# A change to a kernel

A Trainium2 kernel in raw Bass. Each change is traced through the code before it is run; then its result is given, and at the end why.

## The inputs

From the reference program:

~~~python
kernel_name = 'mk_adaln_d1_jaxref_r4_c97d4c'
~~~

The reference program's inputs, by name, type and shape:

~~~text
L0_attn_x: float32 [2, 2048, 256]
L0_attn_rms_mix_w: float32 [256]
L0_attn_rms_ffn_w: float32 [256]
L0_attn_Wg: float32 [256, 256]
L0_attn_bg: float32 [256]
L0_attn_Wv: float32 [256, 256]
L0_attn_bv: float32 [256]
L0_attn_Wd: float32 [256, 256]
L0_attn_bd: float32 [256]
L0_attn_W_gate: float32 [768, 256]
L0_attn_W_up: float32 [768, 256]
L0_attn_W_out: float32 [256, 768]
L0_ffn_router_w: float32 [256, 8]
L0_ffn_w1: float32 [8, 256, 704]
L0_ffn_v1: float32 [8, 256, 704]
L0_ffn_w2: float32 [8, 704, 256]
L0_ffn_bias: float32 [256]
L0_c: float32 [2, 256]
L0_wmod: float32 [256, 1536]
~~~

## The kernel

This version passes the check below. Parts that the changes do not touch are left out, as marked.

~~~python
from contextlib import ExitStack
import numpy as np
import concourse.bass as bass
from concourse import mybir
P = 128
B, S, D = 2, 2048, 256
T = B * S
KD = D // P
BLK = 512
TPB = BLK // P
NBLK = T // BLK
FA = 768
KFA = FA // P
E, F, TOPK = 8, 704, 2
KF = -(-F // P)
F_LAST = F - (KF - 1) * P
FH = F // 2
# ... lines 18 to 22 left out
W13, W2 = KD * 2 * F, KF * D
EXPW = W13 + W2
# ... lines 25 to 34 left out
V_BIAS, V_MIX, V_FFN, V_N = 0, 3 * KD, 4 * KD, 5 * KD
TAB_EXPERT, TAB_ROW, TAB_BUF, TAB_SPLIT, TAB_LOAD, TAB_N = 0, 1, 2, 3, 4, 5
M_S1, M_A1, M_S2, M_A2, M_GBB, M_N = 0, 1, 2, 3, 4, 5
# ... lines 38 to 51 left out
class Block512:
# ... lines 53 to 57 left out
    def near(self, d):
        return Block512(self.n + d, self.turn)
# ... lines 60 to 69 left out
def adaln_moe_kernel(nc, x, gvd_t, gu_t, out_t, vecs, cond_t, wmod, bias, router, w13, w2, consts, out):
# ... lines 71 to 81 left out
    with ctx:
        def sem(name):
            return ctx.enter_context(nc.semaphore(name))
# ... lines 85 to 89 left out
        gates = at("gates", [P, B, 2, D], F32)
# ... lines 91 to 110 left out
        gu_hi, gu_lo = (at(f"gu_{s}", [P, KD, 2 * FA], F32R) for s in ("hi", "lo"))
        out_hi, out_lo = (at(f"out_{s}", [P, KFA, D], F32R) for s in ("hi", "lo"))
        hid_at = place[0]
        hid_hi, hid_lo = (at(f"hid_{s}", [P, KFA, BLK], F32R) for s in ("hi", "lo"))
        gu_raw = at("gu_raw", [P, KD, 2 * FA], F32, hid_at)
        wmod_sb = at("wmod_sb", [P, KD, 6 * D], F32, hid_at + KD * 2 * FA * 4)
        out_raw = at("out_raw", [P, KFA * D], F32, base + KD * 3 * D * 4)
# ... lines 118 to 120 left out
        mod = at("mod", [P, B, M_N, D], F32)
# ... lines 122 to 125 left out
        g_raw = at("g_raw", [P, B * 2 * D], F32, place[0])
# ... lines 127 to 135 left out
        ct_rep = at("ct_rep", [P, KD * B, P], F32, place[0])
# ... lines 137 to 139 left out
        vec = at("vec", [P, V_N], F32)
        rw_sb = at("rw_sb", [P, KD, E], F32)
        bias_row = at("bias_row", [P, D], F32)
# ... lines 143 to 196 left out
        ps = ctx.enter_context(nc.psum_tensor("ps", [P, 8, BLK], F32))
        tp = [ps[:, RING, :], ps[:, RING + 1, :]]
        rt = ps[:, RING + 2, :]
# ... lines 200 to 203 left out
        xf = x.rearrange("b s d -> (b s) d")
        consts_in, mod_in, raw_in = sem("consts_in"), sem("mod_in"), [sem(f"raw_in{n}") for n in range(3)]
# ... lines 206 to 212 stand in the diff
        xh, h_scaled, h_ready = sem("xh"), sem("h_scaled"), sem("h_ready")
        ssq_r, ms_r, rms_r, xn_r = sem("ssq_r"), sem("ms_r"), sem("rms_r"), sem("xn_r")
        xnT_t, xnT_h, xnT_l = sem("xnT_t"), sem("xnT_h"), sem("xnT_l")
        gvd_mm, gvd_act = sem("gvd_mm"), sem("gvd_act")
        xs_r, dec_r, scanned, carried = sem("xs_r"), sem("dec_r"), sem("scanned"), sem("carried")
        sT_t, xa_r = sem("sT_t"), sem("xa_r")
        ssq2_r, ms2_r, rms2_r, xn2_r = sem("ssq2_r"), sem("ms2_r"), sem("rms2_r"), sem("xn2_r")
        xn2T_t, xn2T_h, xn2T_l = sem("xn2T_t"), sem("xn2T_h"), sem("xn2T_l")
        gu_mm = sem("gu_mm")
        sig_r, gg_r, hf_r, hid_h, hid_l = (sem(n) for n in ("sig_r", "gg_r", "hf_r", "hid_h", "hid_l"))
        out_mm, xo_r = sem("out_mm"), sem("xo_r")
        x_again_in = sem("x_again_in")
        xg_r, x1_r = sem("xg_r"), sem("x1_r")
        bn2, aggr2, var_eps2, rstd2_r = sem("bn2"), sem("aggr2"), sem("var_eps2"), sem("rstd2_r")
        xh2, h2_scaled, h2_ready = sem("xh2"), sem("h2_scaled"), sem("h2_ready")
        base_r, base_out = sem("base_r"), sem("base_out")
        hT_t, hT_c = sem("hT_t"), sem("hT_c")
        logit_mm, z_r, exp_r, rank_mm = sem("logit_mm"), sem("z_r"), sem("exp_r"), sem("rank_mm")
        route, chosen_r, slots_r = sem("route"), sem("chosen_r"), sem("slots_r")
        scattered = [sem("scattered0"), sem("scattered1")]
        total_mm, tabs, tab_t = sem("total_mm"), sem("tabs"), sem("tab_t")
        TABS = 13
        slot_steps = sem("slot_steps")
        counted, pads_out = sem("counted"), sem("pads_out")
        freed = {"gvd": (gvd_act, 3 * KD), "out": (xo_r, 2)}
        def bank(kind, q, k):
            return ps[:, ring[kind, q.n, k][0], :]
        def wait_bank(eng, kind, q, k):
# ... lines 241 to 244 left out
            lq = q.near(ln - q.n)
# ... lines 246 to 249 left out
        def load_expert(eng, e, buf):
            def halves(ap):
                return ap if isinstance(e, int) else ap.rearrange("e a b -> (e a) b")
            o = buf * EXPW if isinstance(buf, int) else buf
            a = w13[e] if isinstance(e, int) else halves(w13)[bass.ds(e * D, D), :]
            b = w2[e] if isinstance(e, int) else halves(w2)[bass.ds(e * F, F), :]
            eng.dma_start(raw[:, bass.ds(o, W13)].rearrange("p (k n) -> p k n", k=KD),
                          a.rearrange("(k p) n -> p k n", p=P)).then_inc(raw_loaded, 16)
            eng.dma_start(raw[:, bass.ds(o + W13, W2 - D)].rearrange("p (k n) -> p k n", k=KF - 1),
                          b[0:(KF - 1) * P, :].rearrange("(k p) n -> p k n", p=P)).then_inc(raw_loaded, 16)
# ... lines 260 to 265 stand in the diff
            for r in range(-1, 3):
                step(r, None)
# ... lines 268 to 272 left out
        with nc.Block() as block:
            @block.sync
            def _(sp):
                def load_x(q):
                    if q.n >= 1:
                        sp.wait_ge(xh, q.v)
                    sp.dma_start(x_sb[:], xf[bass.ds(q.half * BLK + q.par * S, BLK), :]
                                 .rearrange("(i p) d -> p i d", p=P)).then_inc(x_in, 16)
                def load_x_again(q):
                    if q.n >= 1:
                        sp.wait_ge(base_out, q.v * 16)
                    sp.dma_start(x_again[:], xf[bass.ds(q.half * BLK + q.par * S, BLK), :]
                                 .rearrange("(i p) d -> p i d", p=P)).then_inc(x_again_in, 16)
                sp.dma_start(ct[:], cond_t).then_inc(mod_in, 16)
                sp.dma_start(wmod_sb[:], wmod.rearrange("(k p) n -> p k n", p=P)).then_inc(mod_in, 16)
                sp.dma_start(cn[:], consts).then_inc(consts_in, 16)
                sp.dma_start(vec[:], vecs).then_inc(consts_in, 16)
                sp.dma_start(bias_row[:], bias.partition_broadcast(P)).then_inc(consts_in, 16)
                sp.dma_start(rw_sb[:], router).then_inc(consts_in, 16)
                load_x(Block512(0))
                sp.dma_start(gvd_raw[:], gvd_t.rearrange("(k p) n -> p k n", p=P)).then_inc(raw_in[0], 16)
                sp.dma_start(gu_raw[:], gu_t.rearrange("(k p) n -> p k n", p=P)).then_inc(raw_in[1], 16)
                sp.dma_start(out_raw[:].rearrange("p (k n) -> p k n", k=KFA),
                             out_t.rearrange("(k p) n -> p k n", p=P)).then_inc(raw_in[2], 16)
                def step(r, turn):
                    q = Block512(r, turn)
# ... lines 299 to 305 stand in the diff
                body(step, sp)
                sp.wait_ge(counted, 1)
                for e in range(E):
                    n = sp.value_load(counts_i[0:1, e:e + 1], min_val=0, max_val=T)
                    sp.dma_start(routed[bass.ds(n + e * REGION, P), :], pad_rows[:]).then_inc(pads_out, 16)
                sp.wait_ge(base_out, NBLK * 16)
                sp.wait_ge(pads_out, E * 16)
            @block.tensor
            def _(pe):
                def three(dst, a_hi, a_lo, b_hi, b_lo, first, last):
                    pe.matmul(dst, a_hi, b_hi, start=first, stop=False)
                    pe.matmul(dst, a_lo, b_hi, start=False, stop=False)
# ... lines 318 to 329 stand in the diff
                        if q.n >= 4:
                            pe.wait_ge(hT_c, (q.v - 4) * KD + c + 1)
# ... lines 332 to 335 left out
                        for i in range(TPB):
                            mm = pe.transpose(tp[c][:, i * P:(i + 1) * P], xn_sb[:, i, c * P:(c + 1) * P], ident)
                        mm.then_inc(xnT_t, 1)
                def gvd(q, units):
                    for n in units:
# ... lines 341 to 345 left out
                        for k in range(KD):
                            mm = three(bank("gvd", q, n), gvd_hi[:, k, w], gvd_lo[:, k, w],
                                       xnT_hi[:, k, :], xnT_lo[:, k, :], k == 0, k == KD - 1)
                        mm.then_inc(gvd_mm, 1)
                def state_transposes(q):
                    pe.wait_ge(carried, (q.v + 1) * KD)
                    for u in range(2):
# ... lines 353 to 356 left out
                        for i in range(2):
                            for c in range(KD):
                                t = (2 * u + i) * P
                                mm = pe.transpose(tp[u][:, i * D + c * P:i * D + (c + 1) * P],
                                                  sg_sb[:, c, t:t + P], ident)
                        mm.then_inc(sT_t, 1)
                def xn2_transposes(q):
                    pe.wait_ge(xn2_r, q.v + 1)
                    for c in range(KD):
                        pe.wait_ge(xa_r, q.v * 2 + c + 1)
                        for i in range(TPB):
                            mm = pe.transpose(tp[c][:, i * P:(i + 1) * P], xn_sb[:, i, c * P:(c + 1) * P], ident)
                        mm.then_inc(xn2T_t, 1)
                def gate_up(q, m):
                    if m == 0:
                        pe.wait_ge(xn2T_l, (q.v + 1) * KD)
                    for j in range(2):
# ... lines 374 to 376 left out
                        for k in range(KD):
                            mm = three(bank("gu", q, n), gu_hi[:, k, w], gu_lo[:, k, w],
                                       xn2T_hi[:, k, :], xn2T_lo[:, k, :], k == 0, k == KD - 1)
                        mm.then_inc(gu_mm, 1)
                def ffn_out(q, u):
# ... lines 382 to 384 left out
                    for i in range(2):
                        t = slice((2 * u + i) * P, (2 * u + i + 1) * P)
                        for k in range(KFA):
                            mm = three(bank("out", q, u)[:, i * D:(i + 1) * D], hid_hi[:, k, t], hid_lo[:, k, t],
                                       out_hi[:, k, :], out_lo[:, k, :], k == 0, k == KFA - 1)
                    mm.then_inc(out_mm, 1)
                def h2_transposes(q):
                    pe.wait_ge(h2_ready, q.v + 1)
                    for c in range(KD):
# ... lines 394 to 397 left out
                        for i in range(TPB):
                            mm = pe.transpose(tp[c][:, i * P:(i + 1) * P], rows[:, q.par, i, c * P:(c + 1) * P], ident)
                        mm.then_inc(hT_t, 1)
                def router_logits(q):
                    pe.wait_ge(hT_c, (q.v + 1) * KD)
                    pe.wait_ge(slots_r, q.v + 1)
                    for i in range(TPB):
                        for k in range(KD):
                            mm = pe.matmul(logits[:, i, :], hT_sb[:, k, i * P:(i + 1) * P], rw_sb[:, k, :],
                                           start=(k == 0), stop=(k == KD - 1))
                    mm.then_inc(logit_mm, 1)
                def rank_tokens(q):
                    pe.wait_ge(chosen_r, q.v + 1)
                    for i in range(TPB):
# ... lines 412 to 414 left out
                        mm = pe.matmul(ranks[:, i, :], ones[:], seen_b[:], start=False, stop=True)
                    mm.then_inc(rank_mm, 1)
                def step(r, turn):
# ... lines 418 to 425 stand in the diff
                        h2_transposes(routing)
                    if 0 <= r < NBLK:
                        gvd(q, [1, 2])
                    if r >= 3:
                        router_logits(routing)
                    if 0 <= r < NBLK:
# ... lines 432 to 438 stand in the diff
                    if r >= 3:
                        rank_tokens(routing)
# ... lines 441 to 447 stand in the diff
                        if m == 4 and 0 <= r < NBLK:
# ... lines 449 to 451 left out
                pe.wait_ge(consts_in, 64)
# ... lines 453 to 457 left out
            @block.scalar
# ... lines 459 to 478 stand in the diff
                        a = act.activation(squares[:, i, :], src[:, i, :], ACT.Square, scale=D ** -0.5, accum_out=dst[:, i:i + 1])
# ... lines 480 to 484 left out
                def xn(q):
# ... lines 486 to 490 left out
                    for i in range(TPB):
                        a = act.activation(xn_sb[:, i, :], h_sb[:, q.par, i, :], ACT.Copy, scale=rms[:, i:i + 1])
                    a.then_inc(xn_r, 1)
                def store_base(q):
                    act.wait_ge(base_r, q.v + 1)
                    act.dma_start(out[bass.ds(q.half * BLK + q.par * S, BLK), :]
                                  .rearrange("(i p) d -> p i d", p=P), x_again[:]).then_inc(base_out, 16)
                def xn_hi(q):
                    for c in range(KD):
# ... lines 500 to 502 left out
                        act.activation(xnT_hi[:, c, :], tp[c], ACT.Copy).then_inc(xnT_h, 1)
                def gvd_activations(q, units):
                    for n in units:
# ... lines 506 to 512 left out
                        act.activation(dst[:, c, :], bank("gvd", q, n), (ACT.Sigmoid, ACT.Tanh, ACT.Sigmoid)[kind],
                                       bias=vec[:, V_BIAS + kind * KD + c:V_BIAS + kind * KD + c + 1]).then_inc(gvd_act, 1)
# ... lines 515 to 524 left out
                def xn2_hi(q):
                    for c in range(KD):
# ... lines 527 to 529 left out
                        act.activation(xn2T_hi[:, c, :], tp[c], ACT.Copy).then_inc(xn2T_h, 1)
# ... lines 531 to 535 left out
                def hidden_hi(q, m):
# ... lines 537 to 539 left out
                    act.activation(hid_hi[:, m, :], hf_sb[:, m % 2, :], ACT.Copy).then_inc(hid_h, 1)
                def h2_copy(q):
                    for c in range(KD):
# ... lines 543 to 545 left out
                        act.activation(hT_sb[:, c, :], tp[c], ACT.Copy).then_inc(hT_c, 1)
                def router_exp(q):
                    act.wait_ge(z_r, q.v + 1)
                    act.activation(ee[:], zz[:], ACT.Exp).then_inc(exp_r, 1)
                def step(r, turn):
# ... lines 551 to 556 stand in the diff
                        gvd_activations(q, [0])
                    if r >= 3:
# ... lines 559 to 565 left out
                    if gvd_on:
                        gvd_activations(q, [3, 4, 5])
# ... lines 568 to 577 stand in the diff
                            gate_sigmoid(ffn, m)
                        if m == 1 and gvd_on:
# ... lines 580 to 590 left out
            def _(v):
# ... lines 592 to 607 left out
                v.wait_ge(consts_in, 64)
                v.tensor_copy(tri[:], cn[:, C_TRI:C_TRI + P])
                v.tensor_copy(tok_f[:].rearrange("p b i -> p (b i)"), cn[:, C_TOK:C_TOK + B * TPB]).then_inc(small_ready, 1)
                v.wait_ge(small_ready, 2)
                v.tensor_copy(pad_rows[:, ROW - 1:ROW], cn[:, C_PAD:C_PAD + 1]).then_inc(small_ready, 1)
                v.wait_ge(cond_sig, 1)
                v.tensor_tensor(ct_sig[:], ct[:], ct_sig[:], ALU.mult).then_inc(cond_act, 1)
# ... lines 615 to 657 stand in the diff
                    v.wait_ge(bn, (q.v + 1) * TPB)
                    v.memset(turn_mark[:], 0.0)
# ... lines 660 to 662 left out
                def front_centre(q):
                    v.wait_ge(x_in, (q.v + 1) * 16)
                    layer_norm_stats(q, x_sb, stats, mv, bn, aggr)
                    for i in range(TPB):
                        a = v.scalar_tensor_tensor(h_sb[:, q.par, i, :], x_sb[:, i, :], mv[:, i, 0:1],
                                                   mod[:, q.par, M_A1, :], ALU.subtract, ALU.mult)
                    a.then_inc(xh, 1)
                def front_scale(q):
                    v.wait_ge(rstd_r, q.v + 1)
                    v.wait_ge(xh, q.v + 1)
                    for i in range(TPB):
                        a = v.scalar_tensor_tensor(h_sb[:, q.par, i, :], h_sb[:, q.par, i, :], rstd[:, i:i + 1],
                                                   mod[:, q.par, M_S1, :], ALU.mult, ALU.add)
                    a.then_inc(h_ready, 1)
                def xn_lo(q):
                    for c in range(KD):
                        v.wait_ge(xnT_h, q.v * KD + c + 1)
                        v.tensor_tensor(xnT_lo[:, c, :], tp[c], f32(xnT_hi[:, c, :]), ALU.subtract).then_inc(xnT_l, 1)
                def scan(q, c):
                    v.wait_ge(gvd_act, q.v * 3 * KD + 3 * c + 3)
                    v.tensor_scalar(dec_sb[:, c, :], dec_sb[:, c, :], 0.998, 0.001, ALU.mult, ALU.add).then_inc(dec_r, 1)
# ... lines 684 to 687 left out
                    v.tensor_tensor_scan(sg_sb[:, c, :], dec_sb[:, c, :], tv_sb[:, c, :], carry[:, q.par, c:c + 1],
                                         ALU.mult, ALU.add).then_inc(scanned, 1)
                def keep_last(q):
                    for c in range(KD):
                        v.wait_ge(scanned, q.v * KD + c + 1)
                        v.tensor_copy(carry[:, q.par, c:c + 1], sg_sb[:, c, BLK - 1:BLK]).then_inc(carried, 1)
                def add_state(q):
                    for u in range(2):
                        v.wait_ge(sT_t, q.v * 2 + u + 1)
                        t = slice(2 * u, 2 * u + 2)
                        v.tensor_tensor(xa_sb[:, q.par, t, :], tp[u].rearrange("p (i d) -> p i d", d=D),
                                        h_sb[:, q.par, t, :], ALU.add).then_inc(xa_r, 1)
                def xn2_lo(q):
                    for c in range(KD):
                        v.wait_ge(xn2T_h, q.v * KD + c + 1)
                        v.tensor_tensor(xn2T_lo[:, c, :], tp[c], f32(xn2T_hi[:, c, :]), ALU.subtract).then_inc(xn2T_l, 1)
                def hidden(q, m):
                    v.wait_ge(sig_r, q.v * KFA + m + 1)
                    v.tensor_tensor(gg_sb[:, m % 2, :], bank("gu", q, 2 * m), sig_sb[:, m % 2, :], ALU.mult).then_inc(gg_r, 1)
# ... lines 707 to 710 left out
                    v.tensor_tensor(hf_sb[:, m % 2, :], bank("gu", q, 2 * m + 1), gg_sb[:, m % 2, :], ALU.mult).then_inc(hf_r, 1)
# ... lines 712 to 718 left out
                def gate_xo(q):
                    v.wait_ge(xo_r, (q.v + 1) * 2)
                    v.tensor_tensor(xo_sb[:], xo_sb[:], gates[:, q.par, 0, :].unsqueeze(1).to_broadcast([P, TPB, D]),
                                    ALU.mult).then_inc(xg_r, 1)
# ... lines 723 to 738 left out
                def softmax_start(q):
# ... lines 740 to 742 left out
                    v.tensor_tensor(zz[:], logits, mx[:].unsqueeze(2).to_broadcast([P, TPB, E]), ALU.subtract).then_inc(z_r, 1)
                def top2(q):
# ... lines 745 to 761 left out
                    link(v.tensor_tensor(chosen[:], hot[:, 0], hot[:, 1], ALU.add))
                    link(v.tensor_copy(chosen_b[:], chosen[:]))
                    v.tensor_tensor(rows[:, q.par, :, D:D + E], chosen[:], pp[:], ALU.mult).then_inc(chosen_r, 1)
                SLOT = 5
                def slots(q):
                    v.wait_ge(rank_mm, q.v + 1)
                    link = chain(slot_steps, q.v * SLOT)
                    link(v.tensor_tensor(pos[:], ranks, cn[:, C_OFF:C_OFF + E].unsqueeze(1).to_broadcast([P, TPB, E]), ALU.add))
                    for k in range(2):
                        i = v.tensor_tensor(pos_k[:, k], pos[:], hot[:, k], ALU.mult)
                    link(i)
                    link(v.tensor_reduce(slot_f[:], pos_k[:], AX.X, ALU.add))
                    v.wait_ge(scattered[q.par], q.half * 32 * TPB + 16)
                    v.tensor_copy(slot_i[:, q.par], slot_f[:])
                    link(v.tensor_reduce(seen_add[:], chosen[:].rearrange("p i e -> p e i"), AX.X, ALU.add))
                    link(v.tensor_tensor(seen[:], seen[:], seen_add[:], ALU.add))
                    v.tensor_copy(seen_b[:], seen[:]).then_inc(slots_r, 1)
                def step(r, turn):
# ... lines 780 to 785 stand in the diff
                        softmax_start(routing)
                    if r + 1 < NBLK:
# ... lines 788 to 793 left out
                        scan(q, 1)
                        keep_last(q)
                    if add_on:
# ... lines 797 to 806 stand in the diff
                        add_ffn(adding, 1)
                        gate_xo(adding)
# ... lines 809 to 848 left out
                link(v.scalar_tensor_tensor(tcol[:, 1:2], cn[:, C_TILE:C_TILE + 1], float(P), tcol[:, 1:2],
                                            ALU.mult, ALU.add))
# ... lines 851 to 854 left out
            def _(g):
                def power(dst, src):
                    return g.tensor_tensor(dst[:], src[:], minus_half[:], ALU.pow)
                def row(b, m):
                    return mod[:, b, m, :].unsqueeze(1).to_broadcast([P, TPB, D])
                def front(q):
                    g.wait_ge(aggr, (q.v + 1) * TPB)
                    g.tensor_tensor(ve[:], mv[:, :, 1], eps_ln[:], ALU.add).then_inc(var_eps, 1)
                    g.wait_ge(var_eps, q.v + 1)
                    power(rstd, ve).then_inc(rstd_r, 1)
                def rms1(q):
                    g.wait_ge(ssq_r, q.v + 1)
                    g.tensor_tensor(ms[:], ssq[:], eps_rms[:], ALU.add).then_inc(ms_r, 1)
                    g.wait_ge(ms_r, q.v + 1)
                    power(rms, ms).then_inc(rms_r, 1)
                def rms_2(q):
                    g.wait_ge(ssq2_r, q.v + 1)
# ... lines 872 to 877 stand in the diff
                def hidden_lo(q, m):
                    g.wait_ge(hid_h, q.v * KFA + m + 1)
                    g.tensor_tensor(hid_lo[:, m, :], hf_sb[:, m % 2, :], f32(hid_hi[:, m, :]), ALU.subtract).then_inc(hid_l, 1)
                def residual(q):
                    g.wait_ge(xg_r, q.v + 1)
                    g.wait_ge(x_again_in, (q.v + 1) * 16)
                    g.tensor_tensor(x_again[:], x_again[:], xo_sb[:], ALU.add).then_inc(x1_r, 1)
                def norm2(q):
                    g.wait_ge(aggr2, (q.v + 1) * TPB)
                    g.tensor_tensor(ve2[:], mv2[:, :, 1], eps_ln[:], ALU.add).then_inc(var_eps2, 1)
                    g.wait_ge(var_eps2, q.v + 1)
                    power(rstd2, ve2).then_inc(rstd2_r, 1)
                def result_base(q):
                    g.wait_ge(xh2, q.v + 1)
                    g.wait_ge(x1_r, q.v + 1)
                    g.tensor_tensor(x_again[:], x_again[:], row(q.par, M_GBB), ALU.add).then_inc(base_r, 1)
                def scatter(q, tiles_of):
# ... lines 895 to 897 left out
                    for i in tiles_of:
                        for k in range(2):
                            g.indirect_dma_start(routed, bass.IndirectOffsetOnAxis(ap=slot_i[:, q.par, k, i:i + 1], axis=0),
                                                 rows[:, q.par, i, :], None)\
                                .then_inc(scattered[q.par], 16)
                def step(r, turn):
                    q = Block512(r, turn)
                    nxt, routing, adding, ffn = q.near(1), q.near(-3), q.near(-2), q.near(-1)
                    gvd_on, add_on, ffn_on, route_on = 0 <= r < NBLK, 2 <= r < NBLK + 2, 1 <= r <= NBLK, r >= 3
                    if r + 1 < NBLK:
                        front(nxt)
                    if gvd_on:
# ... lines 910 to 915 stand in the diff
                        scatter(routing, [0])
                    if add_on:
# ... lines 918 to 929 left out
                        hidden_lo(ffn, 2)
                    if route_on:
# ... lines 932 to 937 stand in the diff
                        hidden_lo(ffn, 4)
                    if route_on:
                        scatter(routing, [3])
                    if ffn_on:
                        hidden_lo(ffn, 5)
# ... lines 943 to 949 stand in the diff
        rows_in = [sem(f"rows_in{n}") for n in range(SLOTS)]
        xT_t, xT_h, xT_l, a_mm, b_mm, gelu_r, hid_r = (sem(n) for n in ("xT_t", "xT_h", "xT_l", "a_mm", "b_mm", "gelu_r", "hid_r"))
        hidT_t, hidT_h, hidT_l, y_mm, y_r = (sem(n) for n in ("hidT_t", "hidT_h", "hidT_l", "y_mm", "y_r"))
        gate_steps, gates_r, y_sum, added = sem("gate_steps"), sem("gates_r"), sem("y_sum"), sem("added")
        padding = sem("padding")
        we_hi, w13_lo, w2_lo = sem("we_hi"), sem("w13_lo"), sem("w2_lo")
        PS_Y, PS_HT, PS_XT = 4, 5, 7
        y_ps, xT_ps = ps[:, PS_Y, 0:D], ps[:, PS_XT, 0:KD * P]
        hidT_ps = ps[:, PS_HT:PS_HT + 2, :].rearrange("p a n -> p (a n)")[:, 0:KF * P]
        PIECES = [(0, 2 * F), (2 * F, 2 * F), (W13, W2)]
        class Tile:
# ... lines 961 to 964 left out
            def near(self, d):
                return Tile(self.n + d, self.turn)
# ... lines 967 to 976 left out
        def entry(eng, which, t, top):
            return eng.value_load(tab[which:which + 1, bass.ds(t.v, 1)], min_val=0, max_val=top)
        def split_behind(eng, t, split):
# ... lines 980 to 983 left out
            with eng.If(flag > 0):
                e, buf = entry(eng, TAB_EXPERT, t, E - 2), entry(eng, TAB_BUF, t, EXPW)
                split(e + 1, buf * -1 + EXPW, t)
        with nc.Block() as block:
            @block.sync
            def _(sp):
                def load_rows(t):
                    row = entry(sp, TAB_ROW, t, E * REGION)
                    if t.n >= SLOTS:
                        sp.wait_ge(xT_t, t.v - SLOTS + 1)
                        sp.wait_ge(gates_r, t.v - SLOTS + 1)
                    sp.dma_start(x_moe[:, t.slot, :], routed[bass.ds(row, P), :]).then_inc(rows_in[t.slot], 16)
                def load_weights(e, buf):
                    sp.wait_ge(w13_lo, e - 1)
                    sp.wait_ge(w2_lo, e - 1)
                    sp.wait_ge(raw_loaded, e * 48)
                    sp.wait_ge(raw_loaded, 48)
                    load_expert(sp, e, buf)
                def load_behind(t):
                    flag = entry(sp, TAB_LOAD, t, 1)
                    with sp.If(flag > 0):
                        e, buf = entry(sp, TAB_EXPERT, t, E - 4), entry(sp, TAB_BUF, t, EXPW)
                        load_weights(e + 3, buf * -1 + EXPW)
                sp.wait_ge(raw_loaded, 48)
# ... lines 1008 to 1016 left out
                with sp.Fori(0, (MOE_TILES - ALONE) // SLOTS, 1) as turn:
# ... lines 1018 to 1020 left out
                for n in range(SLOTS):
                    sp.wait_ge(rows_in[n], ((MOE_TILES + SLOTS - 2 - n) // SLOTS + 1) * 16)
            @block.tensor
            def _(pe):
# ... lines 1025 to 1028 left out
                def x_transposes(t):
                    pe.wait_ge(rows_in[t.slot], t.round * 16 + 16)
                    if t.n >= 1:
                        pe.wait_ge(xT_l, t.v)
# ... lines 1033 to 1039 stand in the diff
                        if t.n >= 1 and n == 0:
                            pe.wait_ge(gelu_r, t.v)
# ... lines 1042 to 1048 stand in the diff
                            mm.then_inc((a_mm, b_mm)[n // 2], 1)
                def hid_transposes(t):
                    pe.wait_ge(hid_r, t.v + 1)
                    if t.n >= 1:
                        pe.wait_ge(hidT_l, t.v)
# ... lines 1054 to 1084 stand in the diff
                def split_hi(e, buf, t):
                    act.wait_ge(raw_loaded, e * 48 + 48)
# ... lines 1087 to 1089 left out
                    for o, n in PIECES:
                        act.activation(w_moe_hi[:, bass.ds(buf + o, n)], raw[:, bass.ds(buf + o, n)], ACT.Copy).then_inc(we_hi, 1)
                def xT_split(t):
# ... lines 1093 to 1095 left out
                    act.activation(xT_moe_hi[:, t.par].rearrange("p k n -> p (k n)"), xT_ps, ACT.Copy).then_inc(xT_h, 1)
                def gelu(t):
# ... lines 1098 to 1100 left out
                    act.activation(gelu_moe[:], ps[:, 0:2, 0:FH], ACT.Gelu).then_inc(gelu_r, 1)
                def hidT_split(t):
# ... lines 1103 to 1105 left out
                    act.activation(hidT_hi[:].rearrange("p k n -> p (k n)"), hidT_ps, ACT.Copy).then_inc(hidT_h, 1)
# ... lines 1107 to 1118 left out
            def _(v):
# ... lines 1120 to 1125 left out
                def take_gates(t):
# ... lines 1127 to 1130 left out
                    v.tensor_copy(g[:, 0:1], x_moe[:, t.slot, bass.ds(e + D, 1)]).then_inc(gate_steps, 1)
                    v.wait_ge(gate_steps, t.v * 2 + 1)
                    v.tensor_tensor(g[:, 2:3], g[:, 0:1], g[:, 1:2], ALU.mult).then_inc(gate_steps, 1)
# ... lines 1134 to 1183 left out
            def _(g):
# ... lines 1185 to 1235 left out
~~~

## The check

Each version is built for the chip and then run in the instruction-level simulator with its race detector on. The run must end, and the outputs must be finite and agree with the reference within bounds. A version can fail by a data race, a semaphore race, a deadlock, NaN or inf, wrong values, a read of memory that it has not written, or a refusal by the build. The simulator fills memory that was never written with NaN and refuses most reads of bytes that still belong to an earlier tile. The race detector takes semaphore waits and drains, with what follows from them, as order. Queue order serves between TensorE's matmuls and transposes, except in the row-tile case below; on another engine it does not order a compute instruction's write after an earlier compute instruction's read, whatever the distance. It also counts as data races, when nothing orders them, two engines on one PSUM bank and 32-partition quadrant, reads included; two matmuls from different row tiles of one tiling mode into one bank and quadrant; and two Pool instructions in which different Q7 cores both read or both write the same 16 partitions, the cores being counted from each operand's start partition. A wait on an engine's compute instruction covers its earlier compute instructions. Most reads of SBUF or PSUM bytes last written under another tensor's name are refused, padding included.

## Change 1, to the kernel above

~~~diff
--- before.py
+++ after.py
@@ -206,7 +206,9 @@
         small_ready = sem("small_ready")
         cond_sig, cond_act, cond_rep = sem("cond_sig"), sem("cond_act"), sem("cond_rep")
         mod_mm, mod_rows = sem("mod_mm"), sem("mod_rows")
-        w_hi, w_lo = sem("w_hi"), sem("w_lo")
+        w_hi, w_lo = ([sem(f"{n}_{part}") for n in ("gvd_w", "gu_w", "out_w")] for part in ("hi", "lo"))
+        gu_scaled = sem("gu_scaled")
+        rows_copied = sem("rows_copied")
         raw_loaded = sem("raw_loaded")
         x_in = sem("x_in")
         bn, aggr, var_eps, rstd_r = sem("bn"), sem("aggr"), sem("var_eps"), sem("rstd_r")
@@ -260,6 +262,9 @@
             eng.dma_start(raw[0:F_LAST, bass.ds(o + EXPW - D, D)], b[(KF - 1) * P:F, :]).then_inc(raw_loaded, 16)
         def mark(g):
             g.tensor_tensor(g_mark[:], cn[:, 0:1], cn[:, 0:1], ALU.add)
+        MOD_UNITS = [(0, 0), (1, 0), (0, 1), (0, 2), (1, 1), (1, 2)]
+        def mod_ps(b, n):
+            return ps[:, 3 * b + n // 2, (n % 2) * D:(n % 2 + 1) * D]
         def f32(ap):
             return ap.bitcast(F32)
         def body(step, stages):
@@ -299,7 +304,8 @@
                     if 1 <= r + 1 < NBLK:
                         load_x(q.near(1))
                     if r == 2:
-                        sp.wait_ge(w_lo, 3)
+                        sp.wait_ge(w_lo[0], 1)
+                        sp.wait_ge(w_lo[2], 1)
                         load_expert(sp, 0, 0)
                     if 2 <= r < NBLK + 2:
                         load_x_again(q.near(-2))
@@ -318,12 +324,11 @@
                     return pe.matmul(dst, a_hi, b_lo, start=False, stop=last)
                 pe.wait_ge(mod_in, 32)
                 pe.wait_ge(cond_rep, 1)
-                for b in range(B):
-                    for n in range(3):
-                        for k in range(KD):
-                            mm = pe.matmul(ps[:, 3 * b + n, :], ct_rep[:, k * B + b, :],
-                                           wmod_sb[:, k, n * BLK:(n + 1) * BLK], start=(k == 0), stop=(k == KD - 1))
-                        mm.then_inc(mod_mm, 1)
+                for b, n in MOD_UNITS:
+                    for k in range(KD):
+                        mm = pe.matmul(ps[:, 3 * b + n, :], ct_rep[:, k * B + b, :],
+                                       wmod_sb[:, k, n * BLK:(n + 1) * BLK], start=(k == 0), stop=(k == KD - 1))
+                    mm.then_inc(mod_mm, 1)
                 def xn_transposes(q):
                     pe.wait_ge(xn_r, q.v + 1)
                     for c in range(KD):
@@ -418,8 +423,9 @@
                     q = Block512(r, turn)
                     routing, adding, ffn = q.near(-3), q.near(-2), q.near(-1)
                     if r == 0:
-                        pe.wait_ge(mod_rows, 1)
-                        pe.wait_ge(w_lo, 1)
+                        pe.wait_ge(mod_rows, 3)
+                        pe.wait_ge(rows_copied, 1)
+                        pe.wait_ge(w_lo[0], 1)
                     if 0 <= r < NBLK:
                         gvd(q, [0])
                     if r >= 3:
@@ -432,7 +438,7 @@
                         gvd(q, range(3, 3 * KD))
                     if 2 <= r < NBLK + 2:
                         if r == 2:
-                            pe.wait_ge(w_lo, 3)
+                            pe.wait_ge(w_lo[2], 1)
                         ffn_out(adding, 0)
                     if r + 1 < NBLK:
                         xn_transposes(q.near(1))
@@ -441,7 +447,7 @@
                     if 2 <= r < NBLK + 2:
                         ffn_out(adding, 1)
                     if r == 1:
-                        pe.wait_ge(w_lo, 2)
+                        pe.wait_ge(w_lo[1], 1)
                     for m in range(KFA):
                         if m == 1 and 0 <= r < NBLK:
                             state_transposes(q)
@@ -459,20 +465,29 @@
             def _(act):
                 act.wait_ge(mod_in, 32)
                 act.activation(ct_sig[:], ct[:], ACT.Sigmoid).then_inc(cond_sig, 1)
-                act.wait_ge(consts_in, 64)
-                act.wait_ge(raw_in[0], 16)
+                def copy_rows():
+                    act.wait_ge(mod_mm, 5)
+                    for b in range(B):
+                        act.activation(g_raw[:, (2 * b) * D:(2 * b + 1) * D], mod_ps(b, 2), ACT.Copy)
+                        i = act.activation(mod[:, b, M_S2, :], mod_ps(b, 3), ACT.Copy)
+                    i.then_inc(rows_copied, 1)
                 def split_gvd():
+                    act.wait_ge(consts_in, 64)
                     act.wait_ge(raw_in[0], 16)
                     for k in range(KD):
                         i = act.activation(gvd_hi[:, k, :], gvd_raw[:, k, :], ACT.Identity, scale=vec[:, V_MIX + k:V_MIX + k + 1])
-                    i.then_inc(w_hi, 1)
+                    i.then_inc(w_hi[0], 1)
                 def split_gu_out():
                     act.wait_ge(raw_in[1], 16)
                     for k in range(KD):
-                        i = act.activation(gu_hi[:, k, :], gu_raw[:, k, :], ACT.Identity, scale=vec[:, V_FFN + k:V_FFN + k + 1])
-                    i.then_inc(w_hi, 1)
+                        act.activation(gu_raw[:, k, :], gu_raw[:, k, :], ACT.Identity,
+                                       scale=vec[:, V_FFN + k:V_FFN + k + 1]).then_inc(gu_scaled, 1)
+                    for k in range(KD):
+                        act.wait_ge(gu_scaled, k + 1)
+                        i = act.activation(gu_hi[:, k, :], gu_raw[:, k, :], ACT.Copy)
+                    i.then_inc(w_hi[1], 1)
                     act.wait_ge(raw_in[2], 16)
-                    act.activation(out_hi[:].rearrange("p k n -> p (k n)"), out_raw[:], ACT.Identity).then_inc(w_hi, 1)
+                    act.activation(out_hi[:].rearrange("p k n -> p (k n)"), out_raw[:], ACT.Copy).then_inc(w_hi[2], 1)
                 def mean_squares(q, squares, src, ready, count, dst, done):
                     act.wait_ge(ready, count)
                     for i in range(TPB):
@@ -551,6 +566,8 @@
                     q = Block512(r, turn)
                     nxt, routing, ffn = q.near(1), q.near(-3), q.near(-1)
                     gvd_on, ffn_on = 0 <= r < NBLK, 1 <= r <= NBLK
+                    if r == -1:
+                        split_gvd()
                     if r >= 3:
                         store_base(routing)
                     if gvd_on:
@@ -568,10 +585,10 @@
                     if r + 1 < NBLK:
                         xn(nxt)
                     if r == -1:
-                        split_gvd()
+                        copy_rows()
                     if r + 1 < NBLK:
                         xn_hi(nxt)
-                    if r == 0:
+                    if r == -1:
                         split_gu_out()
                     for m in range(KFA):
                         if ffn_on:
@@ -615,43 +632,36 @@
                 v.wait_ge(cond_act, 1)
                 v.tensor_copy(ct_rep[:], ct_sig[:].rearrange("p k b -> p (k b)").unsqueeze(2).to_broadcast([P, KD * B, P]))\
                     .then_inc(cond_rep, 1)
-                v.wait_ge(mod_mm, 6)
-                for b in range(B):
-                    m = [ps[:, 3 * b + n // 2, (n % 2) * D:(n % 2 + 1) * D] for n in range(6)]
-                    v.tensor_copy(mod[:, b, M_S1, :], m[0])
-                    v.tensor_scalar(mod[:, b, M_A1, :], m[1], 1.0, None, ALU.add)
-                    v.tensor_copy(g_raw[:, (2 * b) * D:(2 * b + 1) * D], m[2])
-                    v.tensor_copy(mod[:, b, M_S2, :], m[3])
-                    v.tensor_scalar(mod[:, b, M_A2, :], m[4], 1.0, None, ALU.add)
-                    i = v.tensor_copy(g_raw[:, (2 * b + 1) * D:(2 * b + 2) * D], m[5])
-                i.then_inc(mod_rows, 1)
-                gf = gates[:].rearrange("p b g d -> p (b g d)")
-                v.wait_ge(mod_rows, 1)
-                v.scalar_tensor_tensor(gf, g_raw[:], -1.0, g_raw[:], ALU.mult, ALU.max).then_inc(mod_rows, 1)
-                v.tensor_scalar(g_raw[:], g_raw[:], 0.0, 2.0, ALU.is_ge, ALU.mult).then_inc(mod_rows, 1)
-                v.wait_ge(mod_rows, 3)
-                v.tensor_scalar(gf, gf, 0.25, None, ALU.max).then_inc(mod_rows, 1)
-                v.wait_ge(mod_rows, 4)
-                v.scalar_tensor_tensor(gf, g_raw[:], -1.0, gf, ALU.add, ALU.mult).then_inc(mod_rows, 1)
-                v.wait_ge(mod_rows, 5)
-                for b in range(B):
-                    i = v.tensor_tensor(mod[:, b, M_GBB, :], gates[:, b, 1, :], bias_row[:], ALU.mult)
-                i.then_inc(mod_rows, 1)
+                def first_rows(b):
+                    v.wait_ge(mod_mm, b + 1)
+                    v.tensor_copy(mod[:, b, M_S1, :], mod_ps(b, 0))
+                    v.tensor_scalar(mod[:, b, M_A1, :], mod_ps(b, 1), 1.0, None, ALU.add).then_inc(mod_rows, 1)
+                def last_rows():
+                    v.wait_ge(mod_mm, 6)
+                    for b in range(B):
+                        v.tensor_scalar(mod[:, b, M_A2, :], mod_ps(b, 4), 1.0, None, ALU.add)
+                        i = v.tensor_copy(g_raw[:, (2 * b + 1) * D:(2 * b + 2) * D], mod_ps(b, 5))
+                    i.then_inc(mod_rows, 1)
+                def gate_rows():
+                    gf = gates[:].rearrange("p b g d -> p (b g d)")
+                    v.wait_ge(rows_copied, 1)
+                    v.wait_ge(mod_rows, 3)
+                    v.scalar_tensor_tensor(gf, g_raw[:], -1.0, g_raw[:], ALU.mult, ALU.max).then_inc(mod_rows, 1)
+                    v.tensor_scalar(g_raw[:], g_raw[:], 0.0, 2.0, ALU.is_ge, ALU.mult).then_inc(mod_rows, 1)
+                    v.wait_ge(mod_rows, 5)
+                    v.tensor_scalar(gf, gf, 0.25, None, ALU.max).then_inc(mod_rows, 1)
+                    v.wait_ge(mod_rows, 6)
+                    v.scalar_tensor_tensor(gf, g_raw[:], -1.0, gf, ALU.add, ALU.mult).then_inc(mod_rows, 1)
+                    v.wait_ge(mod_rows, 7)
+                    for b in range(B):
+                        i = v.tensor_tensor(mod[:, b, M_GBB, :], gates[:, b, 1, :], bias_row[:], ALU.mult)
+                    i.then_inc(mod_rows, 1)
                 def split_gvd():
-                    v.wait_ge(w_hi, 1)
+                    v.wait_ge(w_hi[0], 1)
                     for k in range(KD):
                         i = v.scalar_tensor_tensor(gvd_lo[:, k, :], gvd_raw[:, k, :], vec[:, V_MIX + k:V_MIX + k + 1],
                                                    f32(gvd_hi[:, k, :]), ALU.mult, ALU.subtract)
-                    i.then_inc(w_lo, 1)
-                def split_gu_out():
-                    v.wait_ge(w_hi, 2)
-                    for k in range(KD):
-                        i = v.scalar_tensor_tensor(gu_lo[:, k, :], gu_raw[:, k, :], vec[:, V_FFN + k:V_FFN + k + 1],
-                                                   f32(gu_hi[:, k, :]), ALU.mult, ALU.subtract)
-                    i.then_inc(w_lo, 1)
-                    v.wait_ge(w_hi, 3)
-                    v.tensor_tensor(out_lo[:].rearrange("p k n -> p (k n)"), out_raw[:],
-                                    f32(out_hi[:].rearrange("p k n -> p (k n)")), ALU.subtract).then_inc(w_lo, 1)
+                    i.then_inc(w_lo[0], 1)
                 def layer_norm_stats(q, x, stats, mv, bn, aggr):
                     for i in range(TPB):
                         v.bn_stats(stats[:, i, :], x[:, i, :]).then_inc(bn, 1)
@@ -780,6 +790,11 @@
                     q = Block512(r, turn)
                     nxt, routing, adding, ffn = q.near(1), q.near(-3), q.near(-2), q.near(-1)
                     gvd_on, add_on, ffn_on, route_on = 0 <= r < NBLK, 2 <= r < NBLK + 2, 1 <= r <= NBLK, r >= 3
+                    if r == -1:
+                        first_rows(0)
+                        v.wait_ge(mod_rows, 1)
+                    if r == 0:
+                        v.wait_ge(mod_rows, 2)
                     if r + 1 < NBLK:
                         front_centre(nxt)
                     if route_on:
@@ -797,10 +812,12 @@
                         add_ffn(adding, 0)
                     if r == -1:
                         split_gvd()
+                        first_rows(1)
+                        last_rows()
                     if r + 1 < NBLK:
                         xn_lo(nxt)
                     if r == 0:
-                        split_gu_out()
+                        gate_rows()
                     if route_on:
                         slots(routing)
                     if add_on:
@@ -872,6 +889,12 @@
                     g.tensor_tensor(ms2[:], ssq2[:], eps_rms[:], ALU.add).then_inc(ms2_r, 1)
                     g.wait_ge(ms2_r, q.v + 1)
                     power(rms2, ms2).then_inc(rms2_r, 1)
+                def split_gu_out():
+                    g.wait_ge(w_hi[1], 1)
+                    g.tensor_tensor(gu_lo[:], gu_raw[:], f32(gu_hi[:]), ALU.subtract).then_inc(w_lo[1], 1)
+                    g.wait_ge(w_hi[2], 1)
+                    g.tensor_tensor(out_lo[:].rearrange("p k n -> p (k n)"), out_raw[:],
+                                    f32(out_hi[:].rearrange("p k n -> p (k n)")), ALU.subtract).then_inc(w_lo[2], 1)
                 def gated_value(q, c):
                     g.wait_ge(gvd_act, q.v * 3 * KD + 3 * c + 2)
                     g.tensor_tensor(tv_sb[:, c, :], sg_sb[:, c, :], tv_sb[:, c, :], ALU.mult).then_inc(xs_r, 1)
@@ -910,6 +933,8 @@
                         gated_value(q, 0)
                     if r + 1 < NBLK:
                         rms1(nxt)
+                    if r == -1:
+                        split_gu_out()
                     if gvd_on:
                         gated_value(q, 1)
                     if route_on:
@@ -932,6 +957,8 @@
                         scatter(routing, [2])
                     if ffn_on:
                         hidden_lo(ffn, 3)
+                    if r == 2:
+                        g.wait_ge(mod_rows, 8)
                     if add_on:
                         result_base(adding)
                     if ffn_on:
@@ -943,7 +970,6 @@
                 g.wait_ge(small_ready, 3)
                 g.dma_start(routed[E * REGION:ROWS, :], pad_rows[:]).then_inc(scattered[0], 16)
                 g.dma_start(out[T:T + P, :], pad_rows[:, 0:D]).then_inc(scattered[1], 16)
-                g.wait_ge(mod_rows, 6)
                 body(step, g)
                 for b in range(2):
                     g.wait_ge(scattered[b], NBLK // 2 * 32 * TPB + 16)
@@ -1033,7 +1059,7 @@
                     for k in range(KD):
                         mm = pe.transpose(xT_ps[:, k * P:(k + 1) * P], x_moe[:, t.slot, k * P:(k + 1) * P], ident)
                     mm.then_inc(xT_t, 1)
-                def first_products(t, e, buf):
+                def first_products(t, e):
                     pe.wait_ge(w13_lo, e + 1)
                     pe.wait_ge(xT_l, t.v + 1)
                     for n in range(4):
@@ -1042,7 +1068,7 @@
                         if t.n >= 1 and n == 2:
                             pe.wait_ge(hid_r, t.v)
                         for k in range(KD):
-                            w = bass.ds(buf + (k * 2 * F + n * FH), FH)
+                            w = bass.ds((e & 1) * EXPW + (k * 2 * F + n * FH), FH)
                             mm = three(ps[:, n, 0:FH], xT_moe_hi[:, t.par, k, :], xT_moe_lo[:, t.par, k, :],
                                        w_moe_hi[:, w], w_moe_lo[:, w], k == 0, k == KD - 1)
                         if n % 2:
@@ -1054,31 +1080,33 @@
                     for k in range(KF):
                         mm = pe.transpose(hidT_ps[:, k * P:(k + 1) * P], hid_moe[:, k * P:(k + 1) * P], ident)
                     mm.then_inc(hidT_t, 1)
-                def second_product(t, e, buf):
+                def second_product(t, e):
                     pe.wait_ge(w2_lo, e + 1)
                     pe.wait_ge(hidT_l, t.v + 1)
                     if t.n >= 1:
                         pe.wait_ge(y_r, t.v)
                     for k in range(KF):
-                        w = bass.ds(buf + (W13 + k * D), D)
+                        w = bass.ds((e & 1) * EXPW + (W13 + k * D), D)
                         mm = three(y_ps, hidT_hi[:, k, :], hidT_lo[:, k, :], w_moe_hi[:, w], w_moe_lo[:, w],
                                    k == 0, k == KF - 1)
                     mm.then_inc(y_mm, 1)
-                def weights_of(t):
-                    return entry(pe, TAB_EXPERT, t, E - 1), entry(pe, TAB_BUF, t, EXPW)
+                kept = pe.alloc_register("expert_of_tile_before")
                 def first(t):
+                    e = entry(pe, TAB_EXPERT, t, E - 1)
                     x_transposes(t)
-                    first_products(t, *weights_of(t))
+                    first_products(t, e)
                     x_transposes(t.near(1))
+                    pe.reg_mov(kept, e)
                 def step(t):
-                    mine, before = weights_of(t), weights_of(t.near(-1))
+                    e = entry(pe, TAB_EXPERT, t, E - 1)
                     hid_transposes(t.near(-1))
-                    first_products(t, *mine)
+                    first_products(t, e)
                     x_transposes(t.near(1))
-                    second_product(t.near(-1), *before)
+                    second_product(t.near(-1), pe.snap(kept, min_val=0, max_val=E - 1))
+                    pe.reg_mov(kept, e)
                 def last(t):
                     hid_transposes(t)
-                    second_product(t, *weights_of(t))
+                    second_product(t, pe.snap(kept, min_val=0, max_val=E - 1))
                 tiles(pe, first, step, last)
             @block.scalar
             def _(act):
~~~

### Trace

1. Hunks in order.
- Semaphores: `w_hi`, `w_lo` become lists of three; `gu_scaled` and `rows_copied` are new.
- `MOD_UNITS` and `mod_ps(b, n)` are added, with bank `3 * b + n // 2`.
- SP: the wait before `load_expert(sp, 0, 0)` becomes `w_lo[0] >= 1` and `w_lo[2] >= 1`.
- PE: modulation products are issued in the order of `MOD_UNITS`. Step 0 waits on `mod_rows` 3, `rows_copied` 1 and `w_lo[0]` 1; later waits use `w_lo[2]` and `w_lo[1]`.
- ACT: `copy_rows` is new, `split_gvd` moves to the start of step -1, and `split_gu_out` moves from step 0 to step -1 and scales `gu_raw` in place.
- DVE: the block that waited on `mod_mm` 6 before `body` is split into `first_rows`, `last_rows` and `gate_rows`; its `split_gu_out` goes.
- Pool: it gains `split_gu_out`, and its wait on `mod_rows` before `body` moves to r == 2 with value 8.
- MoE on PE: the buffer becomes `(e & 1) * EXPW`, and the expert of the previous tile is kept in a register.

2. Counts of `mod_mm`. The units fill: 1 → bank 0, 2 → bank 3, 3 → bank 1, 4 → bank 2, 5 → bank 4, 6 → bank 5. `first_rows(0)` waits for 1 and reads bank 0. `first_rows(1)` waits for 2 and reads bank 3. `copy_rows` waits for 5 and reads `mod_ps(b, 2)` and `mod_ps(b, 3)`, banks 1 and 4. `last_rows` waits for 6 and reads banks 2 and 5. Every read follows its product, and ACT and DVE never share a bank here.

3. Counts of `mod_rows`. `first_rows` gives 1 and 2, `last_rows` 3, then `gate_rows` gives 4 (abs), 5 (sign), 6 (max), 7 (product), 8 (GBB). The abs and sign ops both read `g_raw`, and the sign op writes it in place. Its write follows a read on the same engine without a wait, as in the removed block. Those two lines are carried over unaltered and both wait behind value 3. The max waits for 5 and the product for 6. Pool's wait for 8 before `result_base` matches the total.

4. Next, who reuses banks 0 to 5? Before the change DVE read all six banks ahead of its `body`, so anything behind `front_scale(0)` was also behind those reads. PE's `gvd(q, [0])` at r == 0 now waits on `mod_rows` 3 and `rows_copied` 1, which cover every DVE and ACT read of the six banks. The ring banks are closed by those lines.

5. Does any PE write into PSUM come before step 0? In step -1, `if r + 1 < NBLK: xn_transposes(q.near(1))` holds (0 < 8), so block 0's transposes are issued there. They write `tp[c]`, with `tp = [ps[:, RING, :], ps[:, RING + 1, :]]`. The value of `RING` is not printed, but `rt = ps[:, RING + 2, :]` and `ps` has 8 banks, so RING <= 5. Bank RING therefore lies among the six modulation banks. With the full eight banks in use RING is 5, and `tp[0]` is bank 5, which is unit (1, 2): the source of `mod_ps(1, 4)` and `mod_ps(1, 5)`.

6. What must happen before that PE write? The printed wait is `pe.wait_ge(xn_r, q.v + 1)`, value 1. `if q.n >= 4` does not apply to block 0. Lines 332 to 335 are left out; they stand unchanged from a version where the DVE reads were already covered. `xn_r` comes from ACT's `xn`, which scales `h_sb` by `rms`. `rms` comes from Pool's `rms1`, that from ACT's sums of squares, and those from `h_sb` as written by DVE's `front_scale`.

7. Where is `front_scale(0)` relative to `last_rows` on DVE? Its call is in left-out lines. Yet the printed end of step -1 is `split_gvd()`, `first_rows(1)`, `last_rows()`, then `xn_lo(nxt)` with nothing between. `xn_lo` waits on `xnT_h`, which needs the transposes, `xn_r` and hence `front_scale(0)`. So `front_scale(0)` must stand before `split_gvd()`, and so before `last_rows`, or DVE would stop there for good. `h_ready` therefore says nothing about `last_rows`.

8. Could ACT or Pool carry the order? ACT runs `split_gvd`, then the mean squares, `xn(nxt)`, and only then `copy_rows`. `copy_rows` waits on `mod_mm`, a PE count, not on DVE. Pool in step -1 runs `front`, `rms1`, then `split_gu_out` on `w_hi`. None waits on `mod_rows`. The only PE wait on `mod_rows` is at r == 0, one step after the transposes.

9. Consequence: PE's transpose into bank 5 and DVE's `v.scalar`-style reads of `mod_ps(1, 4)` and `mod_ps(1, 5)` are unordered. On step 8's chain PE may write while DVE is still in `split_gvd`, whose two 768-column fp32 ops stand ahead of `last_rows`. The Trainium skill's PSUM page states that a TensorE write and a VectorE read in one bank and quadrant at once raise a collision and must be guarded by semaphores. All 128 partitions are involved. If PE goes first the gate row of batch 1 would also be wrong. With RING at 4 or less, bank 5 or others nearby would be hit in the same way.
Correction to the wording: the reads are `v.tensor_scalar` and `v.tensor_copy`.

10. Remaining places, briefly. ACT scales `gu_raw` in place per k, and the copies wait on `gu_scaled` k + 1. Pool reads `gu_raw` behind `w_hi[1]`, incremented by the last copy. All Pool operands there are SBUF. PE's `gu` reads wait on `w_lo[1]` at r == 1, and `out` reads on `w_lo[2]` at r == 2. The last store into `hid_hi`, which lies over `gu_raw`, comes at r >= 1; its waits at lines 537 to 539 are left out, though ACT's path passes through PE's gate-up products, which follow `w_lo[1]`.

11. `g_raw` at `place[0]` now lives into step 0. What else lies at that address in those steps is left out, so no finding is drawn.

12. MoE: expert 0 is loaded at offset 0 and each next at `buf * -1 + EXPW`, so the buffer equals `(e & 1) * EXPW`. `kept` is set in `first` and after each `step`'s use, and read through `pe.snap`. For tile t it holds the expert of t - 1. This agrees with the removed `before`.

13. Weighing: no cycle was found, since `last_rows` waits only on PE products issued before `body`. The missing order between `last_rows` and `xn_transposes(0)` exists on every schedule and is met in step -1, earlier than any wrong value could reach an output. A data race on a PSUM bank is the forecast; the remaining doubt is in lines 332 to 335.

Verdict before the run: it fails with a data race (chance of passing: 7 in 100).

### Result

The version failed with a data race.

~~~text
PsumBankConflict: PSUM bank conflict (core 0): PE WRITE(ps) and the earlier DVE READ(ps) both use PSUM bank 5, partitions 0-31, and nothing orders them: the earlier instruction is DVE instruction #41 and engine PE is only synchronized with DVE instructions through #33.
Prior Instruction I-2910 : DVE TensorCopy out=[dt.float32@g_raw_89_set+768:[[1024, 128], [1, 256]]] in=[dt.float32@ps_set+2816:[[4096, 128], [1, 256]]]  update:S[mod_rows]++1
Current Instruction I-395 :  PE Matmult wait:S[xn_r]>=1 out=[dt.float32@ps_set+2560:[[4096, 128], [1, 128]]] in=[dt.float32@cn_50_set:[[314, 128], [1, 128]], dt.float32@xn_sb_91_set:[[1024, 128], [1, 128]]] start_tensor_calc=True stop_tensor_calc=True is_transpose=True tile_size=(128, 128) tile_position=(0, 0) 
~~~

## Trying a fix

Steps 5 to 9 found this fault: PE's I-395, waiting only for `xn_r`, writes bank 5 unordered with `last_rows`, DVE #41; PE knows DVE through #33. PE needs `mod_rows` 3 before block 0's transposes, where the bank is first reused.

~~~diff
--- before.py
+++ after.py
@@ -442,4 +442,6 @@
                         ffn_out(adding, 0)
                     if r + 1 < NBLK:
+                        if r == -1:
+                            pe.wait_ge(mod_rows, 3)
                         xn_transposes(q.near(1))
                     if r >= 3:
~~~

Count 3 comes from the last bank-5 read, so it covers every modulation read on DVE. No cycle appears: `last_rows` needs products issued before `body`, and DVE's `split_gvd` needs ACT's, which precedes `xn`. Later increments of `mod_rows` follow the third on DVE. The remaining risk is a second fault hidden so far: `g_raw` now lives into step 0, and what shares its bytes is left out. That risk is moderate. Chance of passing: 80 in 100.

The patched version passed the check.

The run confirms that the `mod_rows` wait at `r == -1` closes the conflict without a deadlock, and no second fault showed in the simulator; the patched version was not run on a chip. It cures the fault. It gives up the overlap of block 0's transposes with DVE's `split_gvd()`, `first_rows(1)` and `last_rows()`. The `mod_rows` wait kept at `r == 0` is now redundant. No hunk is proven alone.

## Why change 1 failed

The deciding rule is in the check's text and in the Trainium skill's PSUM page: a TensorE write and a VectorE read in one bank and quadrant must be ordered, directly or through a chain of waits. In the passing kernel DVE read all six banks before `body`, ahead of `front_scale(0)`, so the chain that ends in `xn_r` covered those reads. A chip can be harmed: a collision gives wrong data and status 1004, and an early PE write destroys the unread gate row (not run).

The trace in hindsight. The forecast was right, by the real cause. Steps 5 to 9 decided it. The message settles `RING` as 5, which step 5 only bounded and took on the guess of "full eight banks in use", and settles that the left-out lines before the transposes add no cover for the last reads.

Step 10 is loosely worded at "The last store into `hid_hi`": the stores run from r = 1 to r = `NBLK` = 8, and the first of them is the one that matters for `gu_raw`. Steps 7 and 8 inferred the place of `front_scale` and the lack of other waits past left-out lines. Step 3's in-place write after a read also stands in the patched version, which passed. Step 11's open point about `g_raw` raised no fault in that run.

To carry over. When PSUM reads move from before a pipelined loop into its prologue step, list every later PE write into those banks, from that same step on and with the transposes for the next block included. Check that each is ordered, by its own wait or through a chain of waits, after the last read of its bank in the quadrants that it writes.
